# A change to a kernel

A Trainium2 kernel in raw Bass. Each change is traced through the code before it is run; then its result is given, and at the end why.

## The inputs

From the reference program:

~~~python
kernel_name = 'mk_gnn_ffn_d2_gnn_r32_28da9c'
~~~

The reference program's inputs, by name, type and shape:

~~~text
x: float32 [256, 512]
src: int32 [4352]
dst: int32 [4352]
edge_attr_128: float32 [4352, 128]
L0_gnn_W: float32 [512, 512]
L0_gnn_b: float32 [512]
L0_gnn_diffusion_weights: float32 [4]
L0_ffn_gw1: float32 [512, 256]
L0_ffn_gb1: float32 [256]
L0_ffn_gw2: float32 [256, 8]
L0_ffn_gb2: float32 [8]
L0_ffn_we1: float32 [8, 512, 1024]
L0_ffn_be1: float32 [8, 1024]
L0_ffn_we2: float32 [8, 1024, 512]
L0_ffn_be2: float32 [8, 512]
L1_gnn_W1: float32 [512, 640]
L1_gnn_b1: float32 [512]
L1_gnn_W2: float32 [512, 512]
L1_gnn_b2: float32 [512]
L1_gnn_W_ih: float32 [1536, 512]
L1_gnn_W_hh: float32 [1536, 512]
L1_gnn_b_ih: float32 [1536]
L1_gnn_b_hh: float32 [1536]
L1_gnn_gamma: float32 [512]
L1_gnn_beta: float32 [512]
L1_gnn_run_mean: float32 [512]
L1_gnn_run_var: float32 [512]
L1_ffn_router_w: float32 [512, 8]
L1_ffn_router_b: float32 [8]
L1_ffn_Wi: float32 [8, 512, 2048]
L1_ffn_Wh: float32 [8, 512, 2048]
L1_ffn_b: float32 [8, 2048]
L1_ffn_Wo: float32 [8, 512, 512]
L1_ffn_bo: float32 [8, 512]
~~~

## The kernel

This version passes the check below. Parts that the changes do not touch are left out, as marked.

~~~python
import numpy as np
import concourse.bass as bass
from concourse import mybir
from contextlib import ExitStack
P = 128
T = 256
NT = T // P
D = 512
KB = D // P
E = 8
MORE = 2 * T // (P + 1)
EDGES = 4352
ET = EDGES // P
C = 512
EPS = 1e-5
RAW = 4
SPL = 4
# ... lines 18 to 23 stand in the diff
GATH = 5
SUMS = 2
# ... lines 26 to 31 left out
    order = []
    for step in range(E + 1):
# ... lines 34 to 44 left out
CHUNK = {key: n for n, key in enumerate(ORDER)}
# ... lines 46 to 49 left out
PLACE = {key: n for n, key in enumerate(STORE)}
def build(nc, A, out, node_rows):
# ... lines 52 to 55 left out
    AX = mybir.AxisListType.X
    ctx = ExitStack()
    with ctx:
        def sb(name, shape, dt=f32, stack=ctx):
            return stack.enter_context(nc.sbuf_tensor(name, shape, dt))
        def sem(name):
            return ctx.enter_context(nc.semaphore(name))
# ... lines 63 to 72 left out
        src_i = sb("src_i", [P, ET], i32)
        dst_i = sb("dst_i", [P, ET], i32)
        dst_f = sb("dst_f", [P, ET])
        deg = sb("deg", [P, NT])
# ... lines 77 to 81 left out
        iota_b = sb("iota_b", [P, T], bf16)
        more_i = [sb(f"more_i{i}", [P, 1 + MORE], i32) for i in range(2)]
# ... lines 84 to 92 stand in the diff
            g0_rs = sb("g0_rs", [P, NT], f32, st)
            g0_rinv = sb("g0_rinv", [P, NT], f32, st)
# ... lines 95 to 106 stand in the diff
            xe_hi = sb("xe_hi", [P, KB, P], f32r, st)
            xe_lo = sb("xe_lo", [P, KB, P], f32r, st)
# ... lines 109 to 114 left out
            GT = sb("GT", [P, 3, T], f32r, st)
            wslot = sb("wslot", [P, 3], f32, st)
            turner = sb("turner", [P, NT, TURN], f32r, st)
# ... lines 118 to 120 left out
            b_hi = sb("b_hi", [2 * E, 3 * C], f32r, st)
            b_rows = sb("b_rows", [2 * E, 3 * C], f32r, st)
# ... lines 123 to 129 stand in the diff
            topi = sb("topi", [P, NT, 8], u32, st)
            topf = sb("topf", [P, NT, 8], f32, st)
            tw = sb("tw", [P, NT, 4], f32, st)
            oh = sb("oh", [P, NT, 2, E], f32, st)
            mask = sb("mask", [P, NT, E], f32, st)
            comb = sb("comb", [P, NT, E], f32, st)
            combT = sb("combT", [E, T], f32, st)
            posm = sb("posm", [P, NT, E], f32, st)
            penal = sb("penal", [P, NT, E], f32, st)
            tri = sb("tri", [P, T], f32, st)
            over = sb("over", [P, E], f32, st)
# ... lines 141 to 148 left out
            b_out = sb("b_out", [E, D], f32, st)
# ... lines 150 to 152 left out
        with ExitStack() as st:
# ... lines 154 to 186 left out
            g2m = sb("g2m", [P, D], f32, st)
            g2v = sb("g2v", [P, D], f32, st)
# ... lines 189 to 205 stand in the diff
        var_ok = sem("var_ok")
        rstd_ok = sem("rstd_ok")
        consts_ok = sem("consts_ok")
        xn_ok = sem("xn_ok")
        xt_ps = sem("xt_ps")
        xt_sb = sem("xt_sb")
        dve_chain = sem("dve_chain")
        pool_chain = sem("pool_chain")
# ... lines 214 to 240 left out
        class Run:
            def __init__(self, name, layer):
# ... lines 243 to 247 left out
                self.g_built = sem(f"{name}_g_built")
                self.gather_ps = sem(f"{name}_gather_ps")
                self.turn_ps = sem(f"{name}_turn_ps")
                self.xe_cut = sem(f"{name}_xe_cut")
                self.gt_sb = sem(f"{name}_gt_sb")
                self.gates = sem(f"{name}_gates")
                self.h_ok = sem(f"{name}_h_ok")
                self.hT_ps = sem(f"{name}_hT_ps")
                self.hT_hi = sem(f"{name}_hT_hi")
                self.hT_lo = sem(f"{name}_hT_lo")
                self.y_cut = sem(f"{name}_y_cut")
                self.sum_ps = sem(f"{name}_sum_ps")
# ... lines 260 to 262 left out
                self.more_in = [sem(f"{name}_more_in{i}") for i in range(RAW)]
                self.more_hi, self.more_lo, self.more_used = (sem(f"{name}_{n}") for n in (
# ... lines 265 to 269 left out
            def used(self, q):
                return (chunk_used, q + 1) if q < self.end else (self.more_used, q - self.end + 1)
            def lo(self, q):
                return (lo_cut, q + 1) if q < self.end else (self.more_lo, q - self.end + 1)
            def last_in(self, e):
                return self.chunk("in", e, self.n_in - 1)
            def last_out(self, e):
# ... lines 277 to 286 stand in the diff
            "mp", "m_hi", "m_lo", "hot_even", "hot_odd", "sum_ps", "s1", "s1T_ps", "aT", "agg_ps", "agg", "aggT_ps",
            "gi_ps", "rz_in", "rz", "n_in", "n", "rows", "bn", "gsel", "x_base")}
        ea_in = [sem(f"g1_ea_in{i}") for i in range(3)]
        gath_in = [sem(f"g1_gath_in{i}") for i in range(GATH)]
        out_done = sem("out_done")
        block = ctx.enter_context(nc.Block())
        weights = A["weights"]
# ... lines 294 to 301 stand in the diff
                sp.dma_start(raw[n % RAW][:, :, :], source).then_inc(arrived, 16)
            def main(keys):
# ... lines 304 to 307 left out
            def more(run):
                sp.wait_ge(gate["more"], run.layer + 1)
                table = more_i[run.layer]
                number = sp.value_load(table[0:1, 0:1], min_val=0, max_val=MORE)
                for job in range(MORE):
                    with sp.If(number > job):
                        expert = sp.value_load(table[0:1, 1 + job:2 + job], min_val=0, max_val=E - 1)
                        for c in range(EC):
                            q = EC * job + c
                            first = PLACE[(run.tag, "in", 0, 0)] + c
# ... lines 318 to 320 left out
                for job in range(MORE):
                    with sp.If(number > job):
                        sp.wait_ge(run.more_lo, EC * (job + 1))
            def edge_attr(g):
                if g >= 3:
                    sp.wait_ge(g1["ea_hi"], g - 2)
                    sp.wait_ge(g1["ea_lo"], g - 2)
                n = min(GRP, ET - g * GRP) * P
                sp.dma_start(ea[:, g % 3, 0:n], A["ea"][:, g * GRP * P:g * GRP * P + n]).then_inc(ea_in[g % 3], 16)
# ... lines 330 to 332 left out
            sp.wait_ge(layer_done, 2)
# ... lines 334 to 344 left out
        def _(pool):
# ... lines 346 to 385 left out
            for r in range(4):
                pool.dma_start(gb_raw[r:r + 1, :], A["L1_gnn_b_ih" if r % 2 == 0 else "L1_gnn_b_hh"]).then_inc(par3, 16)
# ... lines 388 to 392 left out
            def hot(t):
# ... lines 394 to 399 left out
            for t in range(ET):
                if t >= GATH:
                    pool.wait_ge(g1["mp"], t - GATH + 1)
                pool.indirect_dma_start(
                    out=gath[:, t % GATH, :], out_offset=None, in_=node_rows[:, :],
                    in_offset=bass.IndirectOffsetOnAxis(ap=src_i[:, t:t + 1], axis=0)).then_inc(gath_in[t % GATH], 16)
                if t >= 1 and t % 2:
                    hot(t - 1)
            for n in range(NT):
                bn_link(pool.tensor_tensor(x[:, n, :], x[:, n, :], g2b[:, :], ALU.add))
                pool.tensor_tensor(x[:, n, :], x[:, n, :], xn[:, n, :], ALU.add).then_inc(g1["x_base"], 1)
            root(3)
            pool.iota(sel_v[:, :, :], [[-1, E], [0, P]], base=0, channel_multiplier=1,
                      allow_small_or_imprecise_dtypes=True).then_inc(gate["par"], 1)
# ... lines 414 to 419 stand in the diff
                    act.wait_ge(chunk_used, n - SPL + 1)
                act.activation(whi[n % SPL][:, :, :], raw[n % RAW][:, :, :], ACT.Copy).then_inc(hi_cut, 1)
            def more_hi(run, q):
                act.wait_ge(run.more_in[(q - run.end) % RAW], 16 * ((q - run.end) // RAW + 1))
                act.wait_ge(*run.used(q - SPL))
# ... lines 425 to 427 left out
            def cut_to(n):
                while done[0] < n:
                    cut_hi(done[0])
                    done[0] += 1
            def xT_copy(layer, dst):
                for n in range(NT):
                    act.wait_ge(xt_ps, NT * layer + n + 1)
                    act.activation(dst[:, n, :, :], quarters(B[5 - n]), ACT.Copy).then_inc(xt_sb, 1)
            def experts(run):
                def cuts(upto):
                    cut_to(min(upto, run.base + len(run.order)))
                def xe(e):
                    act.wait_ge(run.gather_ps, e + 1)
                    act.activation(xe_hi[:, :, :], quarters(B[6]), ACT.Copy).then_inc(run.xe_cut, 1)
                def outputs(e):
                    act.wait_ge(*run.used(run.last_out(e)))
                    act.wait_ge(run.gt_sb, e + 1)
                    act.activation(y_hi[:, :], B[7][:, :], ACT.Copy,
                                   scale=wslot[:, e % 3:e % 3 + 1]).then_inc(run.y_cut, 1)
                def turned(e):
                    for b in range(run.banks_h):
                        act.wait_ge(run.hT_ps, run.banks_h * e + b + 1)
                        act.activation(hT_hi[:, KB * b:KB * b + KB, :], quarters(B[5 - b]),
                                       ACT.Copy).then_inc(run.hT_hi, 1)
# ... lines 452 to 469 left out
                for step in range(E):
# ... lines 471 to 479 left out
                    else:
                        act.wait_ge(gate["more"], run.layer + 1)
# ... lines 482 to 502 left out
            cut_to(1)
            for n in range(NT):
# ... lines 505 to 520 stand in the diff
                act.wait_ge(xn_ok, NT * (2 * nth - 1) + NT)
                xT_copy(2 * nth - 1, xnT)
                cut_to(SPL if nth == 1 else CHUNK[LSTM_ORDER[0]] + SPL)
                act.activation(xn_hi[:, :, :], xn[:, :, :], ACT.Copy).then_inc(gate["xn_cut"], 1)
                act.wait_ge(par1, PAR1[nth - 1])
                n = 2 * C if nth == 1 else 3 * C
                act.activation(b_hi[:, 0:n], b_raw[:, 0:n], ACT.Copy).then_inc(gate["xn_cut"], 1)
                if nth == 1:
                    for b in range(2):
                        act.wait_ge(gate["hid_ps"], b + 1)
# ... lines 531 to 537 stand in the diff
            experts(ffn)
            first = CHUNK[("gnn", "W1")]
            cut_to(first + 2)
            for n in range(NT):
                act.wait_ge(xt_ps, 2 * NT + n + 1)
                act.activation(g1_xT_hi[:, n, :, :], quarters(B[5 - n]), ACT.Copy).then_inc(xt_sb, 1)
            act.wait_ge(par2, 16 * 7)
            act.activation(w1e_hi[:, :], w1e[:, :], ACT.Copy).then_inc(g1["w1e_hi"], 1)
            cut_to(first + 3)
            act.wait_ge(par3, 16 * 4)
            act.activation(gb_rows[:, :], gb_raw[:, :], ACT.Copy).then_inc(g1["rows"], 1)
            cut_to(first + SPL)
            def ea_cut(g):
# ... lines 551 to 554 left out
                act.activation(ea_hi[:, g % 2, 0:n], ea[:, g % 3, 0:n], ACT.Copy).then_inc(g1["ea_hi"], 1)
            ea_cut(0)
            ea_cut(1)
            def gh_copy(g, n):
                both_tiles(act, n, g1["gh_ps"], g + 1, CHUNK[("gnn", "Whh", g)])
                act.activation(gh[:, n, g, :], B[(6, 2, 4)[g] + n][:, :], ACT.Copy).then_inc(g1["gh_sb"], 1)
# ... lines 561 to 572 left out
            for n in range(NT):
                act.wait_ge(g1["s1T_ps"], n + 1)
                act.activation(aT_hi[:, n, :, :], quarters(B[6 + n]), ACT.Copy).then_inc(g1["aT"], 1)
# ... lines 576 to 579 left out
            for n in range(NT):
                act.wait_ge(g1["aggT_ps"], n + 1)
                act.activation(aT_hi[:, n, :, :], quarters(B[6 + n]), ACT.Copy).then_inc(g1["aT"], 1)
# ... lines 583 to 593 left out
        def _(dve):
            link = Chain(dve, dve_chain)
            def cut_lo(n):
                dve.wait_ge(hi_cut, n + 1)
                dve.tensor_tensor(wlo[n % SPL][:, :, :], raw[n % RAW][:, :, :],
                                  whi[n % SPL][:, :, :].bitcast(f32), ALU.subtract).then_inc(lo_cut, 1)
            def more_lo(run, q):
                dve.wait_ge(run.more_hi, q - run.end + 1)
                dve.tensor_tensor(wlo[q % SPL][:, :, :], raw[q % RAW][:, :, :],
                                  whi[q % SPL][:, :, :].bitcast(f32), ALU.subtract).then_inc(run.more_lo, 1)
            done = [0]
            def cut_to(n):
# ... lines 606 to 612 stand in the diff
                for n in range(NT):
# ... lines 614 to 619 stand in the diff
                                      ALU.subtract, ALU.mult).then_inc(xn_ok, 1)
            dve.wait_ge(iota_ok, 2)
            for n in range(NT):
# ... lines 623 to 639 stand in the diff
                        dve.wait_ge(g0["used"], t - HOT0 + 1)
                    dve.tensor_scalar(g0_S[:, t % HOT0, :], iota_b[:, :], g0_src_f[:, t:t + 1], None,
# ... lines 642 to 662 stand in the diff
                ins = dve.tensor_tensor(g0_sum[:, n, :], B[6][:, n * T:(n + 1) * T], g0_cnt[:, n, :], ALU.add)
            link(ins)
# ... lines 665 to 693 stand in the diff
                dve.tensor_scalar(tri[:, 0:P], iota_t[:, 0:P], node_id[:, 0:1], None, ALU.is_gt)
                dve.memset(tri[:, P:T], 1.0)
                for n in range(NT):
                    dve.tensor_copy(turner[:, n, 0:P], ident)
                dve.tensor_scalar(turner[:, :, P:TURN], iota_t[:, 0:2 * WJ].unsqueeze(1).to_broadcast([P, NT, 2 * WJ]),
                                  0.0, None, ALU.mult)
                cut_to(SPL if nth == 1 else CHUNK[LSTM_ORDER[0]] + 3)
                dve.wait_ge(gate["xn_cut"], 2 * nth - 1)
                dve.tensor_tensor(xn_lo[:, :, :], xn[:, :, :], xn_hi[:, :, :].bitcast(f32), ALU.subtract)
# ... lines 703 to 735 stand in the diff
                link(dve.tensor_tensor(tw[:, :, 3], tw[:, :, 1], tw[:, :, 2], ALU.mult))
                link(dve.tensor_tensor(oh[:, :, :, :], oh[:, :, :, :],
                                       tw[:, :, 2:4].unsqueeze(3).to_broadcast([P, NT, 2, E]), ALU.mult))
# ... lines 739 to 749 stand in the diff
                dve.scalar_tensor_tensor(out=sel[:, :, :], in0=sel_v[:, :, :], scalar=float(E),
                                         in1=sel_a[:, :, :], op0=ALU.is_equal, op1=ALU.max)
                link(dve.tensor_scalar(alpha[:, :], node_id[0:2 * E, 0:1], float(E), -1.0, ALU.is_ge, ALU.mult))
                n = (2 if nth == 1 else 3) * C
                dve.wait_ge(gate["xn_cut"], 2 * nth)
                dve.scalar_tensor_tensor(out=b_rows[:, 0:n], in0=b_hi[:, 0:n].bitcast(f32),
                                         scalar=alpha[:, 0:1], in1=b_raw[:, 0:n],
                                         op0=ALU.mult, op1=ALU.add).then_inc(gate["rows"], 1)
            def more_experts(nth):
                dve.wait_ge(gate["route"], nth)
# ... lines 760 to 768 left out
            def experts(run):
# ... lines 770 to 772 left out
                def build_g(e):
                    if e >= 2:
                        dve.wait_ge(run.turn_ps, e - 1)
# ... lines 776 to 795 left out
                def turned(e):
                    for b in range(run.banks_h):
                        dve.wait_ge(run.hT_hi, run.banks_h * e + b + 1)
                        dve.tensor_tensor(hT_lo[:, KB * b:KB * b + KB, :], quarters(B[5 - b]),
                                          hT_hi[:, KB * b:KB * b + KB, :].bitcast(f32),
                                          ALU.subtract).then_inc(run.hT_lo, 1)
# ... lines 802 to 816 left out
                def prepare(e):
# ... lines 818 to 830 left out
                    more_link(dve.tensor_scalar(sel_m[:, 1, :], sel_v[:, 0, :], float(E), expert,
                                                ALU.subtract, ALU.is_equal))
                    more_link(dve.tensor_tensor(sel_more[:, job, :], sel_m[:, 0, :], sel_m[:, 1, :], ALU.max))
# ... lines 834 to 839 stand in the diff
                comb_turned(run.layer + 1)
                more_experts(run.layer + 1)
                number = dve.value_load(more_i[run.layer][0:1, 0:1], min_val=0, max_val=MORE)
                for step in range(E):
# ... lines 844 to 861 left out
                    if run.layer == 0 and step == 3:
                        dve.wait_ge(g1["bn"], 2)
                        dve.reciprocal(g2v[:, :], g2v[:, :]).then_inc(g1["bn"], 1)
# ... lines 865 to 897 left out
            first = CHUNK[("gnn", "W1")]
# ... lines 899 to 936 left out
            def hot(t):
# ... lines 938 to 1004 left out
        def _(pe):
            def mm3(ps, xh, xl, wh, wl, first, last):
                pe.matmul(ps, xh, wh, start=first, stop=False)
                pe.matmul(ps, xh, wl, start=False, stop=False)
                return pe.matmul(ps, xl, wh, start=False, stop=last)
# ... lines 1010 to 1021 left out
            def turn_x(layer):
                for n in range(NT):
                    pe.wait_ge(xn_ok, NT * layer + n + 1)
# ... lines 1025 to 1032 stand in the diff
                for k in range(KB):
                    pe.matmul(B[2 + n][:, :], g0_xT_hi[:, n, k, :], whi[0][:, k, :], start=k == 0, stop=False)
            has_chunk(0)
            for n in range(NT):
                pe.wait_ge(xt_sb, n + 1)
                for k in range(KB):
                    pe.matmul(B[2 + n][:, :], g0_xT_hi[:, n, k, :], wlo[0][:, k, :], start=False, stop=False)
# ... lines 1040 to 1069 stand in the diff
                pe.wait_ge(xt_sb, NT * 2 if nth == 1 else 5 * NT)
                if nth == 1:
                    for b in range(2):
# ... lines 1073 to 1076 left out
                        ins.then_inc(gate["hid_ps"], 1)
                    pe.wait_ge(gate["hid_sb"], 2)
                for n in range(NT):
                    for k in range(2 if nth == 1 else KB):
                        lhs = hid[:, k, n * P:(n + 1) * P] if nth == 1 else xnT[:, n, k, :]
# ... lines 1082 to 1084 left out
                ins.then_inc(gate["lg_ps"], 1)
                pe.wait_ge(gate["mask"], nth)
                pe.matmul(B[6][:, 32:32 + E], tri[:, 0:P], mask[:, 0, :], start=True, stop=True)
                pe.matmul(B[6][:, 32 + E:32 + 2 * E], tri[:, P:T], mask[:, 0, :], start=True, stop=False)
                pe.matmul(B[6][:, 32 + E:32 + 2 * E], tri[:, 0:P], mask[:, 1, :], start=False, stop=True)
                pe.matmul(B[6][:, 64:64 + E], tri[:, P:T], mask[:, 0, :], start=True, stop=False)
# ... lines 1091 to 1097 stand in the diff
            def biases(nth):
                pe.wait_ge(gate["combT"], 2 * nth)
# ... lines 1100 to 1102 left out
            def experts(run):
                def gather(e):
# ... lines 1105 to 1110 left out
                    for k in range(KB):
                        for n in range(NT):
                            pe.matmul(quarters(B[6])[:, k, :], xn_hi[:, n, k * P:(k + 1) * P],
                                      G[:, e % 2, n, :], start=n == 0, stop=False)
# ... lines 1115 to 1120 stand in the diff
                    ins.then_inc(run.turn_ps, 1)
                def first_product(e):
                    pe.wait_ge(run.xe_cut, 2 * e + 1)
                    for c in range(run.n_in):
# ... lines 1125 to 1127 left out
                        pe.wait_ge(*run.lo(q))
                        rows = sel[:, e, :] if e < E else sel_more[:, e - E, :]
                        product(B[2 + c][:, :], xe_hi, xe_lo, q, 0, (run.xe_cut, 2 * e + 2), True, False)
                        if e == 0 and c == 0:
                            pe.wait_ge(gate["rows"], run.layer + 1)
                        ins = pe.matmul(B[2 + c][:, :], rows, b_rows[:, c * C:(c + 1) * C],
                                        start=False, stop=True)
                        ins.then_inc(run.used(q)[0], 1)
                def weighted_sum(e):
                    pe.wait_ge(run.y_cut, 2 * e + 2)
                    pe.wait_ge(run.gt_sb, e + 1)
                    for n in range(NT):
                        lhs = GT[:, e % 3, n * P:(n + 1) * P]
# ... lines 1141 to 1145 left out
                def second_product(e):
# ... lines 1147 to 1149 left out
                    for c in range(run.n_out):
                        q = run.chunk("out", e, c)
                        pe.wait_ge(*run.lo(q))
# ... lines 1153 to 1213 left out
            def whh(g, n):
                q = CHUNK[("gnn", "Whh", g)]
                has_chunk(q)
                ps = B[(6, 2, 4)[g] + n]
# ... lines 1218 to 1241 left out
            def edge_sum(t):
                pe.wait_ge(g1["m_lo"], t + 1)
                pe.wait_ge(g1["hot_odd"] if t % 2 else g1["hot_even"], t // 2 + 1)
                for n in range(NT):
                    lhs = onehot[:, t % HOT1, n * P:(n + 1) * P]
# ... lines 1247 to 1275 left out
            for n in range(NT):
                for g in range(3):
                    q = CHUNK[("gnn", "Wih", g)]
                    has_chunk(q)
                    ps = B[2 * g + n]
# ... lines 1281 to 1340 left out
~~~

## The check

Each version is built for the chip and then run in the instruction-level simulator with its race detector on. The run must end, and the outputs must be finite and agree with the reference within bounds. A version can fail by a data race, a semaphore race, a deadlock, NaN or inf, wrong values, a read of memory that it has not written, or a refusal by the build. The simulator fills memory that was never written with NaN and refuses most reads of bytes that still belong to an earlier tile.

## Change 1, to the kernel above

~~~diff
--- before.py
+++ after.py
@@ -18,6 +18,7 @@
 WJ = E + MORE
 TURN = P + 2 * WJ
 HOT0 = 16
+HOTS = (5, 7, 19, ET)
 GRP = 4
 NG = -(-ET // GRP)
 HOT1 = 5
@@ -84,9 +85,20 @@
         rw = sb("rw", [P, KB, E])
         gb = sb("gb", [P, 2, E])
         with ExitStack() as st:
-            g0_src_f = sb("g0_src_f", [P, ET], f32, st)
-            g0_S = sb("g0_S", [P, HOT0, T], bf16, st)
-            g0_D = sb("g0_D", [P, HOT0, T], bf16, st)
+            g0_b = sb("g0_b", [P, D], f32, st)
+            g0_w = sb("g0_w", [P, 4], f32, st)
+            with ExitStack() as st2:
+                g0_src_f = sb("g0_src_f", [P, ET], f32, st2)
+                g0_S = sb("g0_S", [P, HOT0, T], bf16, st2)
+                g0_D = sb("g0_D", [P, HOT0, T], bf16, st2)
+            with ExitStack() as st2:
+                g0_v_hi = sb("g0_v_hi", [P, NT, D], f32r, st2)
+                g0_v_lo = sb("g0_v_lo", [P, NT, D], f32r, st2)
+                g0_ra_hi = sb("g0_ra_hi", [P, NT, T], f32r, st2)
+                g0_ra_lo = sb("g0_ra_lo", [P, NT, T], f32r, st2)
+                g0_sq_hi = sb("g0_sq_hi", [P, NT, T], f32r, st2)
+                g0_sq_lo = sb("g0_sq_lo", [P, NT, T], f32r, st2)
+            hot_space = sb("hot_space", [P, ET + HOT0 * T], f32, st)
             g0_cnt = sb("g0_cnt", [P, NT, T], f32, st)
             g0_sum = sb("g0_sum", [P, NT, T], f32, st)
             g0_adj = sb("g0_adj", [P, NT, T], f32r, st)
@@ -95,12 +107,12 @@
             g0_xT_hi = sb("g0_xT_hi", [P, NT, KB, P], f32r, st)
             g0_xT_lo = sb("g0_xT_lo", [P, NT, KB, P], f32r, st)
             g0_h = sb("g0_h", [P, NT, D], f32, st)
-            g0_cur = sb("g0_cur", [P, NT, D], f32, st)
-            g0_wh = sb("g0_wh", [P, 3, NT, D], f32, st)
-            g0_hi = sb("g0_hi", [P, NT, D], f32r, st)
-            g0_lo = sb("g0_lo", [P, NT, D], f32r, st)
-            g0_b = sb("g0_b", [P, D], f32, st)
-            g0_w = sb("g0_w", [P, 4], f32, st)
+            g0_v = sb("g0_v", [P, NT, D], f32, st)
+            g0_wh = sb("g0_wh", [P, 2, NT, D], f32, st)
+            g0_h_hi = sb("g0_h_hi", [P, NT, D], f32r, st)
+            g0_h_lo = sb("g0_h_lo", [P, NT, D], f32r, st)
+            g0_ra = sb("g0_ra", [P, NT, T], f32, st)
+            g0_rw = sb("g0_rw", [P, 2, NT], f32, st)
         with ExitStack() as st:
             xn_hi = sb("xn_hi", [P, NT, D], f32r, st)
             xn_lo = sb("xn_lo", [P, NT, D], f32r, st)
@@ -123,7 +135,8 @@
             alpha = sb("alpha", [2 * E, 1], f32, st)
             hid = sb("hid", [P, 2, T], f32, st)
             lg = sb("lg", [P, NT, E], f32, st)
-            pr = sb("pr", [P, NT, E], f32, st)
+            low = sb("low", [P, NT, E + 1], f32, st)
+            pr = sb("pr", [P, NT, E + 1], f32, st)
             red = sb("red", [P, NT], f32, st)
             red2 = sb("red2", [P, NT], f32, st)
             top = sb("top", [P, NT, 8], f32, st)
@@ -189,17 +202,17 @@
             b1 = sb("b1", [P, D], f32, st)
             b2 = sb("b2", [P, D], f32, st)
         B = [ctx.enter_context(nc.psum_tensor(f"bank{i}", [P, C], f32)) for i in range(8)]
+        def squared():
+            return B[7][:, :].rearrange("p (n t) -> p n t", n=NT)
         def quarters(bank):
             return bank[:, :].rearrange("p (k t) -> p k t", k=KB)
-        def diffusion_bank(step, n):
-            return 2 + NT * (step % 2) + n
         raw_in = [sem(f"raw_in{i}") for i in range(RAW)]
         hi_cut = sem("hi_cut")
         lo_cut = sem("lo_cut")
         chunk_used = sem("chunk_used")
         layer_done = sem("layer_done")
-        x_in, idx_in, par0, par1, par2, par3 = (sem(n) for n in (
-            "x_in", "idx_in", "par0", "par1", "par2", "par3"))
+        x_in, src_in, dst_in, par0, par1, par2, par3 = (sem(n) for n in (
+            "x_in", "src_in", "dst_in", "par0", "par1", "par2", "par3"))
         PAR1 = (16 * 9, 16 * 12)
         iota_ok = sem("iota_ok")
         half_ok = sem("half_ok")
@@ -277,10 +290,11 @@
                 return self.chunk("out", e, self.n_out - 1)
         ffn, lstm = Run("ffn", 0), Run("lstm", 1)
         gate = {n: sem(f"gate_{n}") for n in (
-            "hid_ps", "hid_sb", "lg_ps", "shift", "exp", "d", "dexp", "mask", "pos_ps", "route",
+            "hid_ps", "hid_sb", "lg_ps", "shift", "exp", "d", "dexp", "mask", "pos_ps", "route", "turner",
             "combT", "more", "xn_cut", "par", "rows")}
-        g0 = {n: sem(f"g0_{n}") for n in ("hot", "used", "cnt", "turn_ps", "adj", "h_ps",
-                                          "cur", "cut", "lo", "ps", "xT_hi", "wh")}
+        g0 = {n: sem(f"g0_{n}") for n in ("hot", "used", "cnt", "turn_ps", "adj", "h_ps", "xT_hi",
+                                          "h", "h_hi", "h_lo", "wh", "u_ps", "ra", "ra_hi", "ra_lo",
+                                          "sq_ps", "sq_hi", "sq_lo", "v", "v_hi", "v_lo", "ps")}
         more_chain = [sem("ffn_more_chain"), sem("lstm_more_chain")]
         g1 = {n: sem(f"g1_{n}") for n in (
             "a_ps", "a_sb", "a_out", "gh_ps", "gh_sb", "w1e_hi", "w1e_lo", "ea_hi", "ea_lo", "e_ps",
@@ -294,8 +308,6 @@
         @block.sync
         def _(sp):
             sp.dma_start(x[:, :, :], A["x"].rearrange("(n p) d -> p n d", p=P)).then_inc(x_in, 16)
-            sp.dma_start(src_i[:, :], A["src"]).then_inc(idx_in, 16)
-            sp.dma_start(dst_i[:, :], A["dst"]).then_inc(idx_in, 16)
             def load(n, former_cut, arrived, source):
                 if former_cut:
                     sp.wait_ge(*former_cut)
@@ -414,6 +426,8 @@
             moe_params(A["lstm_b"], A["L1_ffn_bo"])
         @block.scalar
         def _(act):
+            act.dma_start(src_i[:, :], A["src"]).then_inc(src_in, 16)
+            act.dma_start(dst_i[:, :], A["dst"]).then_inc(dst_in, 16)
             def cut_hi(n):
                 act.wait_ge(raw_in[n % RAW], 16 * (n // RAW + 1))
                 if n >= SPL:
@@ -505,16 +519,25 @@
                 act.wait_ge(xt_ps, n + 1)
                 act.activation(g0_xT_hi[:, n, :, :], quarters(B[5 - n]), ACT.Copy).then_inc(g0["xT_hi"], 1)
             cut_to(2)
-            for i in range(3):
-                for n in range(NT):
-                    act.wait_ge(g0["cur"], NT * i + n + 1)
-                    act.activation(g0_hi[:, n, :], g0_cur[:, n, :], ACT.Copy).then_inc(g0["cut"], 1)
-                if i == 0:
-                    for n in range(NT):
-                        for j in range(3):
-                            act.activation(g0_wh[:, j, n, :], g0_h[:, n, :], ACT.Copy,
-                                           scale=g0_w[:, 2 - j:3 - j]).then_inc(g0["wh"], 1)
-                    cut_to(4)
+            act.wait_ge(g0["used"], ET)
+            for n in range(NT):
+                act.activation(g0_cnt[:, n, :], B[n][:, 0:T], ACT.Copy).then_inc(g0["cnt"], 1)
+            for n in range(NT):
+                act.wait_ge(g0["h"], n + 1)
+                act.activation(g0_h_hi[:, n, :], g0_h[:, n, :], ACT.Copy).then_inc(g0["h_hi"], 1)
+            for n in range(NT):
+                act.activation(g0_wh[:, 0, n, :], g0_h[:, n, :], ACT.Copy, scale=g0_w[:, 2:3]).then_inc(g0["wh"], 1)
+            for n in range(NT):
+                act.wait_ge(g0["ra"], n + 1)
+                act.activation(g0_ra_hi[:, n, :], g0_ra[:, n, :], ACT.Copy).then_inc(g0["ra_hi"], 1)
+            for n in range(NT):
+                act.wait_ge(g0["v"], n + 1)
+                act.activation(g0_v_hi[:, n, :], g0_v[:, n, :], ACT.Copy).then_inc(g0["v_hi"], 1)
+            act.wait_ge(g0["sq_ps"], 1)
+            act.activation(g0_sq_hi[:, :, :], squared(), ACT.Copy).then_inc(g0["sq_hi"], 1)
+            for n in range(NT):
+                act.activation(g0_wh[:, 1, n, :], g0_h[:, n, :], ACT.Copy, scale=g0_w[:, 0:1]).then_inc(g0["wh"], 1)
+            cut_to(4)
             act.wait_ge(g1["bn"], 1)
             act.activation(g2v[:, :], g2v[:, :], ACT.Sqrt).then_inc(g1["bn"], 1)
             def gating(nth):
@@ -531,7 +554,8 @@
                         act.activation(hid[:, b, :], B[2 + b][:, 0:T],
                                        ACT.Relu, bias=gb1[:, b:b + 1]).then_inc(gate["hid_sb"], 1)
                     act.wait_ge(gate["shift"], 1)
-                    act.activation(pr[:, :, :], lg[:, :, :], ACT.Exp).then_inc(gate["exp"], 1)
+                    act.activation(pr[:, :, :], low[:, :, :], ACT.Exp).then_inc(gate["exp"], 1)
+                    cut_to(SPL + 1)
                 act.wait_ge(gate["d"], nth)
                 act.activation(tw[:, :, 1], tw[:, :, 0], ACT.Exp).then_inc(gate["dexp"], 1)
             gating(1)
@@ -606,7 +630,7 @@
                 while done[0] < n:
                     cut_lo(done[0])
                     done[0] += 1
-            def layernorm(layer):
+            def layernorm(layer, between=None):
                 for n in range(1 if layer == 3 else 0, NT):
                     ins = dve.bn_stats(stats[:, n, :], x[:, n, :])
                 link(ins)
@@ -614,6 +638,8 @@
                     ins = dve.bn_aggr(mv[:, n, :], stats[:, n, :])
                 link(ins)
                 dve.tensor_scalar(var_eps[:, :], mv[:, :, 1], EPS, None, ALU.add).then_inc(var_ok, 1)
+                if between:
+                    between()
                 dve.wait_ge(rstd_ok, layer + 1)
                 for n in range(NT):
                     dve.tensor_scalar(xn[:, n, :], x[:, n, :], mv[:, n, 0:1], rstd[:, n:n + 1],
@@ -623,17 +649,11 @@
                 ins = dve.tensor_scalar(eye2[:, n, :], iota_t[:, :], node_id[:, n:n + 1], None, ALU.is_equal)
             link(ins)
             link(dve.tensor_copy(iota_b[:, :], iota_t[:, :]))
-            dve.wait_ge(x_in, 16)
-            layernorm(0)
-            dve.wait_ge(idx_in, 32)
+            dve.wait_ge(src_in, 16)
             dve.tensor_copy(g0_src_f[:, :], src_i[:, :]).then_inc(consts_ok, 1)
+            dve.wait_ge(dst_in, 16)
             dve.tensor_copy(dst_f[:, :], dst_i[:, :]).then_inc(consts_ok, 1)
             dve.wait_ge(consts_ok, 2)
-            cut_to(1)
-            for n in range(NT):
-                dve.wait_ge(g0["xT_hi"], n + 1)
-                dve.tensor_tensor(g0_xT_lo[:, n, :, :], quarters(B[5 - n]),
-                                  g0_xT_hi[:, n, :, :].bitcast(f32), ALU.subtract).then_inc(xt_sb, 1)
             def edge_hots(first, last):
                 for t in range(first, last):
                     if t >= HOT0:
@@ -642,21 +662,20 @@
                                       ALU.is_equal)
                     dve.tensor_scalar(g0_D[:, t % HOT0, :], iota_b[:, :], dst_f[:, t:t + 1], None,
                                       ALU.is_equal).then_inc(g0["hot"], 1)
-            edge_hots(0, HOT0)
+            edge_hots(0, HOTS[0])
+            dve.wait_ge(x_in, 16)
+            layernorm(0, lambda: edge_hots(HOTS[0], HOTS[1]))
+            edge_hots(HOTS[1], HOTS[2])
+            cut_to(1)
+            for n in range(NT):
+                dve.wait_ge(g0["xT_hi"], n + 1)
+                dve.tensor_tensor(g0_xT_lo[:, n, :, :], quarters(B[5 - n]),
+                                  g0_xT_hi[:, n, :, :].bitcast(f32), ALU.subtract).then_inc(xt_sb, 1)
+            edge_hots(HOTS[2], HOTS[3])
             dve.wait_ge(par0, 32)
             for n in range(NT):
                 both_tiles(dve, n, g0["h_ps"], 1, 0)
-                link(dve.tensor_tensor(g0_h[:, n, :], B[2 + n][:, :], g0_b[:, :], ALU.add))
-                dve.tensor_scalar(g0_cur[:, n, :], g0_h[:, n, :], g0_w[:, 3:4], None,
-                                  ALU.mult).then_inc(g0["cur"], 1)
-            edge_hots(HOT0, ET)
-            for n in range(NT):
-                dve.wait_ge(g0["cut"], n + 1)
-                dve.tensor_tensor(g0_lo[:, n, :], g0_cur[:, n, :], g0_hi[:, n, :].bitcast(f32),
-                                  ALU.subtract).then_inc(g0["lo"], 1)
-            dve.wait_ge(g0["used"], ET)
-            for n in range(NT):
-                dve.tensor_copy(g0_cnt[:, n, :], B[n][:, 0:T]).then_inc(g0["cnt"], 1)
+                dve.tensor_tensor(g0_h[:, n, :], B[2 + n][:, :], g0_b[:, :], ALU.add).then_inc(g0["h"], 1)
             dve.wait_ge(g0["turn_ps"], 1)
             dve.wait_ge(g0["cnt"], NT)
             for n in range(NT):
@@ -665,29 +684,49 @@
             for n in range(NT):
                 dve.scalar_tensor_tensor(out=g0_adj[:, n, :], in0=g0_sum[:, n, :], scalar=1.0,
                                          in1=eye2[:, n, :], op0=ALU.min, op1=ALU.add).then_inc(g0["adj"], 1)
+            for n in range(NT):
+                dve.wait_ge(g0["h_hi"], n + 1)
+                dve.tensor_tensor(g0_h_lo[:, n, :], g0_h[:, n, :], g0_h_hi[:, n, :].bitcast(f32),
+                                  ALU.subtract).then_inc(g0["h_lo"], 1)
             dve.wait_ge(g0["adj"], NT)
             link(dve.tensor_reduce(g0_rs[:, :], g0_adj[:, :, :].bitcast(f32), AX, ALU.add))
             link(dve.tensor_scalar(g0_rs[:, :], g0_rs[:, :], 1.0, None, ALU.max))
             link(dve.reciprocal(g0_rinv[:, :], g0_rs[:, :]))
-            dve.wait_ge(g0["wh"], 3 * NT)
-            for i in range(3):
-                for n in range(NT):
-                    dve.wait_ge(g0["ps"], NT * i + n + 1)
-                    dve.scalar_tensor_tensor(out=g0_cur[:, n, :], in0=B[diffusion_bank(i, n)][:, :],
-                                             scalar=g0_rinv[:, n:n + 1], in1=g0_wh[:, i, n, :],
-                                             op0=ALU.mult, op1=ALU.add).then_inc(g0["cur"], 1)
-                    if i < 2:
-                        dve.wait_ge(g0["cut"], NT * (i + 1) + n + 1)
-                        dve.tensor_tensor(g0_lo[:, n, :], g0_cur[:, n, :], g0_hi[:, n, :].bitcast(f32),
-                                          ALU.subtract).then_inc(g0["lo"], 1)
-                    else:
-                        dve.wait_ge(g0["cur"], NT * 3 + n + 1)
-                        link(dve.scalar_tensor_tensor(out=x[:, n, :], in0=g0_cur[:, n, :], scalar=0.0,
-                                                      in1=x[:, n, :], op0=ALU.max, op1=ALU.add))
-                if i == 0:
-                    dve.tensor_reduce(deg[:, :], B[6][:, :].rearrange("p (n t) -> p n t", n=NT), AX, ALU.add)
-                if i == 0:
-                    cut_to(2)
+            for n in range(NT):
+                dve.tensor_scalar(g0_ra[:, n, :], g0_adj[:, n, :].bitcast(f32), g0_rinv[:, n:n + 1], None,
+                                  ALU.mult).then_inc(g0["ra"], 1)
+            for i, w in ((0, 3), (1, 1)):
+                ins = dve.tensor_scalar(g0_rw[:, i, :], g0_rinv[:, :], g0_w[:, w:w + 1], None, ALU.mult)
+            link(ins)
+            for n in range(NT):
+                dve.wait_ge(g0["ra_hi"], n + 1)
+                dve.tensor_tensor(g0_ra_lo[:, n, :], g0_ra[:, n, :], g0_ra_hi[:, n, :].bitcast(f32),
+                                  ALU.subtract).then_inc(g0["ra_lo"], 1)
+            for n in range(NT):
+                dve.wait_ge(g0["u_ps"], n + 1)
+                dve.wait_ge(g0["wh"], n + 1)
+                dve.scalar_tensor_tensor(out=g0_v[:, n, :], in0=B[2 + n][:, :], scalar=g0_rw[:, 0, n:n + 1],
+                                         in1=g0_wh[:, 0, n, :], op0=ALU.mult, op1=ALU.add).then_inc(g0["v"], 1)
+            for n in range(NT):
+                dve.wait_ge(g0["v_hi"], n + 1)
+                dve.tensor_tensor(g0_v_lo[:, n, :], g0_v[:, n, :], g0_v_hi[:, n, :].bitcast(f32),
+                                  ALU.subtract).then_inc(g0["v_lo"], 1)
+            dve.wait_ge(g0["sq_hi"], 1)
+            dve.tensor_tensor(g0_sq_lo[:, :, :], squared(), g0_sq_hi[:, :, :].bitcast(f32),
+                              ALU.subtract).then_inc(g0["sq_lo"], 1)
+            for n in range(NT):
+                dve.wait_ge(g0["wh"], NT + n + 1)
+                ins = dve.scalar_tensor_tensor(out=g0_wh[:, 1, n, :], in0=B[2 + n][:, :],
+                                               scalar=g0_rw[:, 1, n:n + 1], in1=g0_wh[:, 1, n, :],
+                                               op0=ALU.mult, op1=ALU.add)
+            link(ins)
+            for n in range(NT):
+                dve.wait_ge(g0["ps"], n + 1)
+                link(dve.scalar_tensor_tensor(out=g0_h[:, n, :], in0=B[4 + n][:, :], scalar=g0_rinv[:, n:n + 1],
+                                              in1=g0_wh[:, 1, n, :], op0=ALU.mult, op1=ALU.add))
+                link(dve.scalar_tensor_tensor(out=x[:, n, :], in0=g0_h[:, n, :], scalar=0.0,
+                                              in1=x[:, n, :], op0=ALU.max, op1=ALU.add))
+            dve.tensor_reduce(deg[:, :], B[6][:, :].rearrange("p (n t) -> p n t", n=NT), AX, ALU.add)
             dve.drain().then_inc(layer_done, 1)
             def gating(nth):
                 layernorm(2 * nth - 1)
@@ -703,33 +742,39 @@
                 dve.wait_ge(par1, PAR1[0])
                 dve.wait_ge(gate["lg_ps"], nth)
                 ps = B[6][:, 0:NT * E].rearrange("p (n e) -> p n e", n=NT)
-                dst = lg if nth == 1 else pr
-                link(dve.tensor_tensor(dst[:, :, :], ps, gb[:, nth - 1:nth, :].to_broadcast([P, NT, E]), ALU.add))
-                if nth == 1:
-                    link(dve.tensor_reduce(red[:, :], lg[:, :, :], AX, ALU.max))
-                    dve.tensor_tensor(lg[:, :, :], lg[:, :, :],
-                                      red[:, :].unsqueeze(2).to_broadcast([P, NT, E]), ALU.subtract)\
-                       .then_inc(gate["shift"], 1)
-                    dve.wait_ge(gate["exp"], 1)
-                    link(dve.tensor_reduce(red2[:, :], pr[:, :, :], AX, ALU.add))
-                    link(dve.reciprocal(red[:, :], red2[:, :]))
-                    link(dve.tensor_tensor(pr[:, :, :], pr[:, :, :],
-                                           red[:, :].unsqueeze(2).to_broadcast([P, NT, E]), ALU.mult))
+                link(dve.tensor_tensor(lg[:, :, :], ps, gb[:, nth - 1:nth, :].to_broadcast([P, NT, E]), ALU.add))
                 for m in range(NT):
-                    ins = dve.max(top[:, m, :], pr[:, m, :])
+                    ins = dve.max(top[:, m, :], lg[:, m, :])
                 link(ins)
                 for m in range(NT):
-                    ins = dve.max_index(topi[:, m, :], top[:, m, :], pr[:, m, :])
+                    ins = dve.max_index(topi[:, m, :], top[:, m, :], lg[:, m, :])
                 link(ins)
-                dve.tensor_tensor(tw[:, :, 0], top[:, :, 1], top[:, :, 0], ALU.subtract).then_inc(gate["d"], 1)
                 link(dve.tensor_copy(topf[:, :, :], topi[:, :, :]))
                 link(dve.tensor_tensor(oh[:, :, :, :],
                                        iota_t[:, 0:E].unsqueeze(1).unsqueeze(1).to_broadcast([P, NT, 2, E]),
                                        topf[:, :, 0:2].unsqueeze(3).to_broadcast([P, NT, 2, E]), ALU.is_equal))
                 dve.tensor_tensor(mask[:, :, :], oh[:, :, 0, :], oh[:, :, 1, :], ALU.add)\
                    .then_inc(gate["mask"], 1)
+                if nth == 1:
+                    dve.tensor_tensor(low[:, :, 0:E], lg[:, :, :], top[:, :, 0:1].to_broadcast([P, NT, E]),
+                                      ALU.subtract)
+                    dve.tensor_tensor(low[:, :, E], top[:, :, 1], top[:, :, 0], ALU.subtract)\
+                       .then_inc(gate["shift"], 1)
+                else:
+                    dve.tensor_tensor(tw[:, :, 0], top[:, :, 1], top[:, :, 0], ALU.subtract).then_inc(gate["d"], 1)
                 dve.wait_ge(gate["mask"], nth)
-                dve.tensor_scalar(penal[:, :, :], mask[:, :, :], -1000.0, 1000.0, ALU.mult, ALU.add)
+                link(dve.tensor_scalar(penal[:, :, :], mask[:, :, :], -1000.0, 1000.0, ALU.mult, ALU.add))
+                dve.wait_ge(gate["pos_ps"], nth)
+                ps = B[6][:, 32:32 + NT * E].rearrange("p (n e) -> p n e", n=NT)
+                link(dve.tensor_tensor(posm[:, :, :], ps, penal[:, :, :], ALU.add))
+                dve.tensor_scalar(over[:, :], B[6][:, 64:64 + E], float(P), None, ALU.is_gt).then_inc(gate["route"], 1)
+            def expert_weights(nth):
+                if nth == 1:
+                    dve.wait_ge(gate["exp"], 1)
+                    link(dve.tensor_reduce(red2[:, :], pr[:, :, 0:E], AX, ALU.add))
+                    link(dve.reciprocal(red[:, :], red2[:, :]))
+                    link(dve.tensor_scalar(tw[:, :, 1], pr[:, :, E], 1.0, None, ALU.subtract))
+                    dve.tensor_tensor(tw[:, :, 0], tw[:, :, 1], red[:, :], ALU.mult).then_inc(gate["d"], 1)
                 dve.wait_ge(gate["dexp"], nth)
                 link(dve.tensor_scalar(tw[:, :, 2], tw[:, :, 1], 1.0, None, ALU.add))
                 link(dve.reciprocal(tw[:, :, 2], tw[:, :, 2]))
@@ -739,11 +784,7 @@
                 link(dve.tensor_tensor(comb[:, :, :], oh[:, :, 0, :], oh[:, :, 1, :], ALU.add))
                 link(dve.tensor_copy(turner[:, :, P:P + E], comb[:, :, :]))
                 dve.tensor_tensor(turner[:, :, P + WJ:P + WJ + E], comb[:, :, :],
-                                  turner[:, :, P:P + E].bitcast(f32), ALU.subtract)
-                dve.wait_ge(gate["pos_ps"], nth)
-                ps = B[6][:, 32:32 + NT * E].rearrange("p (n e) -> p n e", n=NT)
-                link(dve.tensor_tensor(posm[:, :, :], ps, penal[:, :, :], ALU.add))
-                dve.tensor_scalar(over[:, :], B[6][:, 64:64 + E], float(P), None, ALU.is_gt).then_inc(gate["route"], 1)
+                                  turner[:, :, P:P + E].bitcast(f32), ALU.subtract).then_inc(gate["turner"], 1)
             def bias_rows(nth):
                 dve.wait_ge(gate["par"], 1 if nth == 1 else 3)
                 link(dve.tensor_scalar(sel_a[:, :, :], sel_v[:, :, :], 0.0, None, ALU.is_equal))
@@ -834,6 +875,7 @@
                     build_g(e)
                 build_g(0)
                 build_g(1)
+                expert_weights(run.layer + 1)
                 bias_rows(run.layer + 1)
                 xe(0)
                 cuts(run.base + SPL)
@@ -1025,8 +1067,16 @@
                     for k in range(KB):
                         ins = pe.transpose(quarters(B[5 - n])[:, k, :], xn[:, n, k * P:(k + 1) * P], ident)
                     ins.then_inc(xt_ps, 1)
-            pe.wait_ge(consts_ok, 1)
+            def count_edges(first, last):
+                for t in range(first, last):
+                    pe.wait_ge(g0["hot"], t + 1)
+                    for n in range(NT):
+                        ins = pe.matmul(B[n][:, 0:T], g0_S[:, t % HOT0, n * P:(n + 1) * P], g0_D[:, t % HOT0, :],
+                                        start=t == 0, stop=t == ET - 1)
+                    ins.then_inc(g0["used"], 1)
+            count_edges(0, HOTS[1])
             turn_x(0)
+            count_edges(HOTS[1], HOTS[2])
             pe.wait_ge(hi_cut, 1)
             for n in range(NT):
                 pe.wait_ge(g0["xT_hi"], n + 1)
@@ -1040,30 +1090,38 @@
                     ins = pe.matmul(B[2 + n][:, :], g0_xT_lo[:, n, k, :], whi[0][:, k, :], start=False,
                                     stop=k == KB - 1)
                 ins.then_inc(g0["h_ps"] if n == 0 else chunk_used, 1)
-            for t in range(ET):
-                pe.wait_ge(g0["hot"], t + 1)
-                for n in range(NT):
-                    ins = pe.matmul(B[n][:, 0:T], g0_S[:, t % HOT0, n * P:(n + 1) * P], g0_D[:, t % HOT0, :],
-                                    start=t == 0, stop=t == ET - 1)
-                ins.then_inc(g0["used"], 1)
+            count_edges(HOTS[2], HOTS[3])
             pe.wait_ge(g0["cnt"], NT)
             for a in range(NT):
                 for b in range(NT):
                     ins = pe.transpose(B[6][:, b * T + a * P:b * T + (a + 1) * P],
                                        g0_cnt[:, a, b * P:(b + 1) * P], ident)
             ins.then_inc(g0["turn_ps"], 1)
-            for i in range(3):
-                for a, b in ((0, 0), (0, 1), (1, 0), (1, 1)):
-                    m, n = (a, b) if i < 2 else (b, a)
-                    if i == 0:
-                        pe.wait_ge(g0["adj"], m + 1)
-                    pe.wait_ge(g0["lo"], NT * i + m + 1)
-                    lhs = g0_adj[:, m, n * P:(n + 1) * P]
-                    ps = B[diffusion_bank(i, n)]
-                    pe.matmul(ps[:, :], lhs, g0_hi[:, m, :], start=m == 0, stop=False)
-                    ins = pe.matmul(ps[:, :], lhs, g0_lo[:, m, :], start=False, stop=m == NT - 1)
-                    if m == NT - 1:
-                        ins.then_inc(g0["ps"], 1)
+            pe.wait_ge(g0["adj"], NT)
+            for part, ready in ((g0_h_hi, g0["h_hi"]), (g0_h_lo, g0["h_lo"])):
+                for m in range(NT):
+                    pe.wait_ge(ready, m + 1)
+                    for n in range(NT):
+                        ins = pe.matmul(B[2 + n][:, :], g0_adj[:, m, n * P:(n + 1) * P], part[:, m, :],
+                                        start=part is g0_h_hi and m == 0, stop=part is g0_h_lo and m == NT - 1)
+                        if part is g0_h_lo and m == NT - 1:
+                            ins.then_inc(g0["u_ps"], 1)
+            pe.wait_ge(g0["ra_lo"], NT)
+            for n in range(NT):
+                for m in range(NT):
+                    pe.matmul(squared()[:, n, :], g0_adj[:, m, n * P:(n + 1) * P], g0_ra_hi[:, m, :],
+                              start=m == 0, stop=False)
+                    ins = pe.matmul(squared()[:, n, :], g0_adj[:, m, n * P:(n + 1) * P], g0_ra_lo[:, m, :],
+                                    start=False, stop=m == NT - 1)
+            ins.then_inc(g0["sq_ps"], 1)
+            pe.wait_ge(g0["sq_hi"], 1)
+            pe.wait_ge(g0["v_lo"], NT)
+            pe.wait_ge(g0["sq_lo"], 1)
+            for n in range(NT):
+                for m in range(NT):
+                    hi, lo = (part[:, m, n * P:(n + 1) * P] for part in (g0_sq_hi, g0_sq_lo))
+                    ins = mm3(B[4 + n][:, :], hi, lo, g0_v_hi[:, m, :], g0_v_lo[:, m, :], m == 0, m == NT - 1)
+                ins.then_inc(g0["ps"], 1)
             def gating(nth):
                 turn_x(2 * nth - 1)
                 pe.wait_ge(par1, PAR1[0])
@@ -1091,7 +1149,7 @@
                 pe.matmul(B[6][:, 64:64 + E], tri[:, P:T], mask[:, 1, :], start=False, stop=True)\
                   .then_inc(gate["pos_ps"], 1)
             def turn_comb(nth):
-                pe.wait_ge(gate["route"], nth)
+                pe.wait_ge(gate["turner"], nth)
                 for n in range(NT):
                     ins = pe.matmul(B[7][0:E, n * P:(n + 1) * P], comb[:, n, :], ident, start=True, stop=True)
                 ins.then_inc(gate["combT"], 1)
@@ -1115,6 +1173,8 @@
                             ins = pe.matmul(quarters(B[6])[:, k, :], xn_lo[:, n, k * P:(k + 1) * P],
                                             G[:, e % 2, n, :], start=False, stop=n == NT - 1)
                     ins.then_inc(run.gather_ps, 1)
+                    if e == 0:
+                        pe.wait_ge(gate["turner"], run.layer + 1)
                     for n in range(NT):
                         ins = pe.matmul(B[5][:, n * TURN:(n + 1) * TURN], G[:, e % 2, n, :],
                                         turner[:, n, :], start=True, stop=True)
~~~

### Trace

1. Hunks in order.
 - Constants: `HOTS = (5, 7, 19, ET)`.
 - SBUF: `g0_b` and `g0_w` move to the front. `g0_src_f/S/D` and `g0_v_hi..g0_sq_lo` share one start in two `st2` stacks, and `hot_space` covers it. `g0_v`, `g0_h_hi/lo`, `g0_ra` and `g0_rw` are new. `low` is new and `pr` is wider.
 - PSUM: `squared()` on B[7]; `diffusion_bank` is gone.
 - Semaphores: `src_in`, `dst_in`, `turner` and a new g0 list.
 - The index DMAs go from SP to ACT.
 - ACT: copies the counts and makes the new hi parts; `Exp` reads `low`; `cut_to(SPL + 1)` is added.
 - DVE: one-hots in four pieces, new diffusion algebra, gating split into `gating` and `expert_weights`.
 - PE: `count_edges` in pieces, u, squared and final products, waits on `turner`.

2. Does the shared space fit? `g0_src_f` 34*4 = 136 B, S and D 16*256*2 = 8192 B each: 16520 B. The second set is 4096+4096+4*2048 = 16384 B. `hot_space` is (34+4096)*4 = 16520 B and starts where they start. By the printed sizes the space covers both sets.

3. Can the second set overwrite live one-hots? The first writer is ACT on `g0_ra_hi`, after `act.wait_ge(g0["used"], ET)`. `used` = 34 means PE finished its 34th pair, itself after `hot` = 34, so all DVE reads of `g0_src_f` and writes of S and D precede it. DVE writes `g0_ra_lo` only after `ra_hi`. `g0_v_hi` and the sq pair come later still. Ordered.

4. Can the pieces of one-hots deadlock? DVE builds 0..4, starts layernorm, builds 5..6, then waits on rstd. PE counts 0..6 and waits for `xn_ok`, which DVE gives. DVE builds 7..18; t=16 wants `used` 1, t=18 wants 3, and PE has 7. PE counts to 19. DVE then waits for `xT_hi`, which ACT gives after `turn_x(0)`. DVE builds 19..33; t=33 wants `used` 18, and PE reached 19 before its x products. PE computes h, then counts 19..33. No cycle. `rstd_ok` is raised in left-out lines.

5. PE lost `pe.wait_ge(consts_ok, 1)`. Who covers `ident`? The `hot` waits, since the first hot follows the linked `eye2` loop and the `iota_b` link. DVE waits for `src_in` 16 and `dst_in` 16, one DMA each, so no shared count.

6. Count groups in B[0] and B[1] stay open across `turn_x(0)` and the h products. Those write B[5], B[4], B[2] and B[3]. The Trainium skill's PSUM page says a first matmul clears bits only in its own bank, so the sums survive.

7. ACT copies B[0] and B[1] after `used` 34 and raises `cnt` to 2. PE transposes into B[6] and raises `turn_ps`. DVE has by then h from B[2+n], guarded by `both_tiles`, and goes on to `g0_sum` and `g0_adj` after both waits.

8. Is the algebra right? Old: v = w3·A·h + w2·h, then A·v + w1·h, then A·(that) + w0·h, with A = Rinv·Adj. New: u = Adj·h; `g0_rw` 0 = rinv·w3, `g0_wh` 0 = w2·h, giving the same v. `squared` = Adj^T·Rinv·Adj and the last product gives sq^T·v. Adj is count plus its transpose, clipped, plus eye: symmetric, so sq is too. rinv·sq·v = A·A·v. `g0_wh` 1 = w0·h + rinv·w1·u. The sum equals the old one. Adj holds 0, 1, 2, exact as f32r, so two products suffice there and `mm3` serves the last.

9. Accumulation flags. u: start only for hi, m=0; stop only for lo, m=1; order hi0, hi1, lo0, lo1 per bank. `squared`: n=0 finishes four matmuls in columns 0:256 before n=1 starts in 256:512. The second start clears bits, not data, and nothing adds to n=0 again. Final: B[4], B[5], six matmuls each, start on m=0.

10. PSUM sharing. PE rewrites B[2+n] after `adj` 2 and `h_hi`, both after DVE read h there. B[7] is read by ACT after `sq_ps`, by DVE after `sq_hi`. DVE reads u twice, and PE touches B[2] next in gating, behind `xn_ok` of layer 1. B[4+n] was last read for xT, behind `xt_sb`. The closing `deg` reduction reads B[6] before the drain and that `xn_ok`. No collision.

11. Waits in the ACT/DVE/PE ring: h, h_hi, h_lo, u_ps; ra, ra_hi, ra_lo, sq_ps; v, v_hi, v_lo. ACT's order is cnt, h_hi, wh 0, ra_hi, v_hi, sq_hi, wh 1. DVE's is h, adj, h_lo, ra, ra_lo, v, v_lo, sq_lo, wh 1. PE's is u, squared, final. Each wait looks back to an earlier item. `wh` reaches 2, then 4, and DVE asks 1, 2, 3, 4. `g0_w` reaches ACT through `h`, which follows DVE's `par0` wait.

12. Same-engine reads. `g0_rw` and `g0_rinv` are linked. `g0_ra` and `g0_v` are read back by DVE only after ACT's hi part. `g0_wh` 1 is linked before the last step. DVE overwrites `g0_h` after `wh` 4, so ACT's reads are over.

13. DVE's `cut_to(2)` in the diffusion is gone; is a cut missing? DVE does `cut_to(SPL)` in gating. ACT's new chunk 4 wants `chunk_used` 1, given by the h product, and raw slot 0, whose lo cut is done. The load's own wait stands partly in left-out lines, but lo cuts 0..3 do not depend on this ACT point.

14. Gating 1: `low` columns 0..7 = lg − top0, column 8 = top1 − top0; all nine are written before `shift`, raised by the later instruction. `tw0` = (pr8 − 1)/sum = p2 − p1, as before. `tw1` is scratch read before `d`, then rewritten by ACT, and DVE waits for `dexp`. For nth=2 `d` is raised in gating.

15. ACT waits for `d` 1 before `experts(ffn)`; DVE raises it after `build_g(0)` and `build_g(1)`. The printed part of `build_g` waits only for e ≥ 2. PE's B[5] turn product for e=0 now waits for `turner`, raised after both turner writes; `turn_comb` waits for the same, after `comb` is linked. `turner` reaches 1 and 2. `comb_turned` runs later on DVE. `posm` reads `penal` through a link. No cycle.

16. Could a reader use `comb` on `route` alone? The printed one, `turn_comb`, moved to `turner`; others are left out.

17. Space: g0 shrinks by about 2 KiB, the MoE stack grows 80 B. Semaphores grow by 12. The neighbours' exact addresses are left out, so no fault can be shown from them.

18. Forecast: the riskiest access is ACT and DVE writing into the one-hots' old bytes, closed by `act.wait_ge(g0["used"], ET)`. The printed lines show no fault, so a pass is expected; the residue is in unseen lines.

Verdict before the run: it passes the check (chance of passing: 82 in 100).

### Result

The version passed the check. It also gave the right result on a Trainium2 chip.

## Why change 1 passed

A near version failed with a data race:

~~~text
RaceCondition: Single-core race (core 0)
WRITE(b_out) without proper synchronization with prior op WRITE(g0_b) that updates par0 to 16, but this WRITE only waited on par0 >= 0. Both are SDMA packets (numbered per (queue, engine) ring, over the whole run, in the order their producers registered them): prior is packets on SWDGE queue 0 (qPoolDynamic) engines 0,1,2,3,4,5,6,7,8,9,10,11,12,13,14,15 (#0 on engine 0); current is packets on SWDGE queue 0 (qPoolDynamic) engines 0,1,2,3,4,5,6,7 (#10 on engine 0): the two DMAs spray these bytes over their engines differently (or the simulator does not know which engine moves which byte of one o [cut]
[cut]
~~~

From that version to this one:

~~~diff
--- before.py
+++ after.py
@@ -86,7 +86,18 @@
         gb = sb("gb", [P, 2, E])
         with ExitStack() as st:
-            g0_src_f = sb("g0_src_f", [P, ET], f32, st)
-            g0_S = sb("g0_S", [P, HOT0, T], bf16, st)
-            g0_D = sb("g0_D", [P, HOT0, T], bf16, st)
+            g0_b = sb("g0_b", [P, D], f32, st)
+            g0_w = sb("g0_w", [P, 4], f32, st)
+            with ExitStack() as st2:
+                g0_src_f = sb("g0_src_f", [P, ET], f32, st2)
+                g0_S = sb("g0_S", [P, HOT0, T], bf16, st2)
+                g0_D = sb("g0_D", [P, HOT0, T], bf16, st2)
+            with ExitStack() as st2:
+                g0_v_hi = sb("g0_v_hi", [P, NT, D], f32r, st2)
+                g0_v_lo = sb("g0_v_lo", [P, NT, D], f32r, st2)
+                g0_ra_hi = sb("g0_ra_hi", [P, NT, T], f32r, st2)
+                g0_ra_lo = sb("g0_ra_lo", [P, NT, T], f32r, st2)
+                g0_sq_hi = sb("g0_sq_hi", [P, NT, T], f32r, st2)
+                g0_sq_lo = sb("g0_sq_lo", [P, NT, T], f32r, st2)
+            hot_space = sb("hot_space", [P, ET + HOT0 * T], f32, st)
             g0_cnt = sb("g0_cnt", [P, NT, T], f32, st)
             g0_sum = sb("g0_sum", [P, NT, T], f32, st)
@@ -101,14 +112,6 @@
             g0_h_hi = sb("g0_h_hi", [P, NT, D], f32r, st)
             g0_h_lo = sb("g0_h_lo", [P, NT, D], f32r, st)
-            g0_v_hi = sb("g0_v_hi", [P, NT, D], f32r, st)
-            g0_v_lo = sb("g0_v_lo", [P, NT, D], f32r, st)
             g0_ra = sb("g0_ra", [P, NT, T], f32, st)
-            g0_ra_hi = sb("g0_ra_hi", [P, NT, T], f32r, st)
-            g0_ra_lo = sb("g0_ra_lo", [P, NT, T], f32r, st)
-            g0_sq_hi = sb("g0_sq_hi", [P, NT, T], f32r, st)
-            g0_sq_lo = sb("g0_sq_lo", [P, NT, T], f32r, st)
             g0_rw = sb("g0_rw", [P, 2, NT], f32, st)
-            g0_b = sb("g0_b", [P, D], f32, st)
-            g0_w = sb("g0_w", [P, 4], f32, st)
         with ExitStack() as st:
             xn_hi = sb("xn_hi", [P, NT, D], f32r, st)
~~~

The place that could most easily have broken is the small DMA-loaded pair `g0_b`, `g0_w`. The g0 and MoE stacks reuse the same bytes. In the near version the pair stood last, behind separate `g0_v_hi`, `g0_v_lo` and ra/sq parts. Summing the printed shapes puts `g0_b` at bytes 73896 to 75944 of the stack. The message says that the DMA write of `b_out` met the DMA write of `g0_b` and had waited only for `par0 >= 0`. Both were on the Pool queue, and the Trainium skill's DMA page says that one queue does not order a DMA's write after an earlier DMA's write.

Here `hot_space` closes an overlay of the one-hots and the late parts, and the g0 stack ends at 59576 bytes, against 61608 in the passing kernel. To overlap the near version's `g0_b`, the 2048-byte `b_out` must start above 71848, so no g0 buffer now reaches it; allocator padding is not printed, but the margin is over 12000 bytes. `g0_b` lies at the front, likely under `xn_hi`, which ACT writes only after `act.wait_ge(xn_ok, NT * (2 * nth - 1) + NT)`, behind DVE's last g0 work.

The overlay itself is safe through `act.wait_ge(g0["used"], ET)`.

The trace in hindsight. The forecast was right. Step 3 decided the overlay: all 34 count pairs are finished before `g0_ra_hi` is written. Step 2's 16520 and 16384 bytes and step 17's shrinkage (2032 bytes) hold on recount, as do 80 bytes and 12 semaphores. However, step 1 lists that `g0_b` and `g0_w` move and no later step asks which DMA or copy next writes their old and new bytes; that is the near version's fault. Step 17 left it open as addresses left out, although the g0 offsets can be summed. Steps 4, 13, 15 and 16 rested partly on left-out lines (`rstd_ok`, the load's wait, the rest of `build_g`, other `comb` readers); the pass settles these for the simulator.

To carry over. When a change grows or reorders one of several SBUF stacks that share bytes, sum the offsets and find which early DMA loads of the next stack now land on its DMA-loaded buffers, since being issued on the same queue does not order a DMA's write after an earlier DMA's write.
